# A change to a kernel

A Trainium2 kernel in raw Bass. Each change is traced through the code before it is run; then its result is given, and at the end why.

## The inputs

From the reference program:

~~~python
kernel_name = 'mk_seq_postln_d1_jaxref_r8_d602ba'
_drawn_inputs = setup_inputs
def setup_inputs(seed: int=0):
    np.random.seed(seed)
    _w = jnp.asarray
    def _L0_attn_setup():
        import jax, jax.numpy as jnp
        import numpy as np
        DIM = 128
        N_HEADS = 16
        B, T = (2, 256)
        key = jax.random.key(seed)
        ks = jax.random.split(key, 9)
        s = 1.0 / np.sqrt(DIM)
        return {'x': jax.random.normal(ks[0], (B, T, DIM), dtype=jnp.float32), 'Wq': jax.random.normal(ks[1], (DIM, DIM), dtype=jnp.float32) * s, 'bq': jnp.zeros((DIM,), dtype=jnp.float32), 'Wk': jax.random.normal(ks[2], (DIM, DIM), dtype=jnp.float32) * s, 'bk': jnp.zeros((DIM,), dtype=jnp.float32), 'Wv': jax.random.normal(ks[3], (DIM, DIM), dtype=jnp.float32) * s, 'bv': jnp.zeros((DIM,), dtype=jnp.float32), 'Wo': jax.random.normal(ks[4], (DIM, DIM), dtype=jnp.float32) * s, 'bo': jnp.zeros((DIM,), dtype=jnp.float32)}
    _L0_attn_in = _L0_attn_setup()
    def _L0_ffn_setup():
        import jax, jax.numpy as jnp
        import numpy as np
        B, S, D, E, F = (2, 128, 128, 14, 256)
        key = jax.random.key(seed)
        k0, k1, k2, k3 = jax.random.split(key, 4)
        h = jax.random.normal(k0, (B, S, D), jnp.float32)
        gate_w = jax.random.normal(k1, (E, D), jnp.float32) * 0.02
        w1 = jax.random.normal(k2, (E, D, F), jnp.float32) * (1.0 / np.sqrt(D).astype(np.float32))
        b1 = jnp.zeros((E, F), jnp.float32)
        w2 = jax.random.normal(k3, (E, F, D), jnp.float32) * (1.0 / np.sqrt(F).astype(np.float32))
        b2 = jnp.zeros((E, D), jnp.float32)
        return {'h': h, 'gate_w': gate_w, 'w1': w1, 'b1': b1, 'w2': w2, 'b2': b2}
    _L0_ffn_in = _L0_ffn_setup()
    _d = {'L0_attn_x': _L0_attn_in['x'], 'L0_attn_Wq': _L0_attn_in['Wq'], 'L0_attn_bq': _L0_attn_in['bq'], 'L0_attn_Wk': _L0_attn_in['Wk'], 'L0_attn_bk': _L0_attn_in['bk'], 'L0_attn_Wv': _L0_attn_in['Wv'], 'L0_attn_bv': _L0_attn_in['bv'], 'L0_attn_Wo': _L0_attn_in['Wo'], 'L0_attn_bo': _L0_attn_in['bo'], 'L0_ffn_gate_w': _L0_ffn_in['gate_w'], 'L0_ffn_w1': _L0_ffn_in['w1'], 'L0_ffn_b1': _L0_ffn_in['b1'], 'L0_ffn_w2': _L0_ffn_in['w2'], 'L0_ffn_b2': _L0_ffn_in['b2']}
    _x0 = _d['L0_attn_x']
    _d['L0_attn_x'] = jax.random.normal(jax.random.fold_in(jax.random.key(seed), 1), (8, 512, 128), dtype=_x0.dtype)
    del _x0
    return _d
def setup_inputs(seed=0):
    import zlib
    import numpy as np
    out = dict(_drawn_inputs(seed))
    spreads = {'L0_attn_bq': (0.0, 0.63),
     'L0_attn_bk': (0.0, 0.8),
     'L0_attn_bv': (0.0, 0.1),
     'L0_attn_bo': (0.0, 0.1),
     'L0_ffn_b1': (0.0, 0.348),
     'L0_ffn_b2': (0.0, 0.1)}
    factors = {}
    for name, (base, spread) in spreads.items():
        noise = np.random.default_rng([zlib.crc32(name.encode()), seed]).standard_normal(out[name].shape)
        drawn = base * np.exp(spread * noise) if base else spread * noise
        out[name] = jnp.asarray(drawn.astype(out[name].dtype))
    for name, factor in factors.items():
        out[name] = (out[name] * factor).astype(out[name].dtype)
    return out
~~~

## The kernel

This version passes the check below. Parts that the changes do not touch are left out, as marked.

~~~python
from contextlib import ExitStack
import concourse.bass as bass
from concourse import mybir
ALU = mybir.AluOpType
ACT = mybir.ActivationFunctionType
AX = mybir.AxisListType
F32 = mybir.dt.float32
F32R = mybir.dt.float32r
BF16 = mybir.dt.bfloat16
I32 = mybir.dt.int32
U32 = mybir.dt.uint32
def post_ln_attention_moe(nc, x, xT, WqT, bq, WkT, bk, WvT, bv, WoT, bo, gateT, w1, b1T, w2, b2, out):
    B, T, D = x.shape
    P = 128
    H = 16
    HD = D // H
    NQ = T // P
    NG = H // 4
    E, _, F = w1.shape
    FC = F // P
    NTOK = B * T
    TILES = NTOK // P
    TOPK = 2
    REG = NTOK + P
    ROW = D + 4
# ... lines 26 to 28 left out
    RING = 4
# ... lines 30 to 37 left out
    FULL = 32
# ... lines 39 to 44 left out
    NBANK = 10
    NUNIT = 5
    EB = NQ * E
    with ExitStack() as ctx:
# ... lines 49 to 63 left out
        DG = D + E
# ... lines 65 to 73 left out
        PER = NQ * TOPK * D
        side = sb("side", [P, 3 * PER])
        part = {n: side[:, T // 2 * at:T // 2 * (at + 1)].bitcast(BF16)
                for at, n in enumerate(("q_1", "q_2", "q_3", "k_1", "k_2", "k_3"))}
# ... lines 78 to 82 left out
        vst = sb("vst", [P, NQ, H, 48])
        nmax = sb("nmax", [P, NG, 16])
        nmrows = sb("nmrows", [P, 2, 32], BF16)
        probs = sb("probs", [P, 2, 2, 5 * T])
# ... lines 87 to 89 left out
        o_sb = sb("o_sb", [P, TB, 32])
# ... lines 91 to 100 left out
        x1s = [[sb(f"x1_{parity}_{choice}", [P, NQ, ROW]) for choice in ("first", "second")]
               for parity in ("even", "odd")]
        xr = sb("xr", [P, TILES * D])
# ... lines 104 to 110 left out
        rank = sb("rank", [P, NQ, E])
# ... lines 112 to 149 left out
        def fin_o(q):
            home = vst[:].rearrange("p i h w -> p (i h w)") if q < 3 else \
                side[:] if q < KNOWN else experts[:].rearrange("p e f -> p (e f)")
            at = (q % 3) * PER
# ... lines 154 to 164 left out
        psum = ctx.enter_context(nc.psum_tensor("psum", [P, 8, T], F32))
        ps_s = psum[:, 0:4, :].rearrange("p (s k) t -> p s k t", s=2)
        ps_t = psum[:, 4:6, :]
        ps_o = psum[:, 6, :]
        ps_m = psum[:, 7, :]
        S = {n: sem(n) for n in """
# ... lines 171 to 178 left out
            stats_ready aggr_ready vpe_ready rstd_ready moff_link moff_ready x1_ready x1_ids x1b_ready xr_copied
# ... lines 180 to 185 left out
        ITEMS = ("ot", "q", "k", "va", "vb", "on", "woa", "wob", "rk")
        filled = {n: sem(n + "_filled") for n in ITEMS if n not in ("ot", "on")}
        drained = {n: sem(n + "_drained") for n in ITEMS if n not in ("q", "k")}
        xs_loaded = [sem(f"xs_loaded_{r}") for r in range(STEP)]
        scattered = [sem(f"scattered_{parity}") for parity in ("even", "odd")]
        y_scattered = [sem(f"y_scattered_{r}") for r in range(STEP)]
# ... lines 192 to 234 stand in the diff
            return LINKS_POOL * min(b, KNOWN) + 2 * max(b - KNOWN, 0)
        def closing(b):
            return b == B - 1
        def last_group(b, c):
            return closing(b) and c == NG - 1
        def ahead(b, c, n):
            return b + (c + n) // NG, (c + n) % NG
        def owner(b, c, item):
# ... lines 243 to 262 stand in the diff
                body(b, b % 2)
        def multiply(eng, c):
            first = HD * (c - 1)
            eng.tensor_tensor(o_sb[:, :, first:first + 2 * HD].rearrange("p n (two d) -> p n two d", two=2),
                              ov[:].rearrange("p n (two w) -> p n two w", two=2)[:, :, :, 0:HD],
                              rz[:].unsqueeze(3).to_broadcast([P, TB, 2, HD]), ALU.mult).then_inc(S["o_ready"], 1)
        def lookup(engine, row, top, j):
            at = j if j < FULL else j - FULL
            _, found = nc.values_load_multi_w_load_instructions(
                tile_ei[j >= FULL][row:row + 1, at:at + LOOK], engines=(engine,), min_val=0, max_val=top,
# ... lines 273 to 283 left out
        def late(engine, j, n):
            first = j - lags(engine, j)[n]
# ... lines 286 to 306 left out
        def tile_live(j, count=NT):
            return 0 <= j < count
        def seg(g, j):
            h = g % 2
            at = {0: h * T, 1: 2 * T + h * T, 3: 2 * T + h * T + 3 * P, 2: 4 * T + h * 2 * P}[j]
            return at, T - P * j
        def pad_rows(eng, engine, first, end):
            eng.wait_ge(S["free_known"], 1)
            _, rows = nc.values_load_multi_w_load_instructions(
# ... lines 316 to 321 left out
        def _(sp):
# ... lines 323 to 350 left out
            def load_stacks(b, c, odd):
                if b == 0 and c == 0:
                    return
                if not (b == 0):
                    sp.wait_ge(S["st_filled"], (b - 1) * NBANK * NG + (c + 1) * NBANK)
# ... lines 356 to 363 left out
            def send_maxima(b, c):
                _, oc, n = owner(b, c, "m")
                sp.wait_ge(S["m_turned"], n + 1)
                if live(b):
                    sp.wait_ge(S["st_filled"], (b * NG + c) * NBANK + 1)
# ... lines 369 to 371 left out
            def store_part(b, name, n, odd):
# ... lines 373 to 378 left out
                first = 4 * HD if b == 0 else 0
                sp.dma_start(rows[first:P], part[f"{name}_{n}"][first:P, :].unsqueeze(1).to_broadcast(
                    [P - first, rows.shape[1], T])).then_inc(S[name + "_stored"], 16)
            def store_parts(b, name, odd):
                if name == "q" or not (b == 1):
                    for cc in range(NG):
                        taken = b if name == "q" else b - 1
                        if cc == 0:
                            taken = taken - 1
                        if not (taken == 0):
                            sp.wait_ge(qk_loaded[cc], taken * 48)
                for n in (1, 2, 3):
                    store_part(b, name, n, odd)
            def load_tiles(first, end):
                for j in range(first, end):
                    if (j - first) % LOOK == 0:
                        found = lookup(mybir.EngineType.SP, 1, DUMP, j)
                    if j >= STEP:
                        sp.wait_ge(y_scattered[j % STEP], 16 * (j // STEP))
                    sp.dma_start(xs[:, j % STEP, :], xs_dram[bass.ds(found[(j - first) % LOOK], P), :]
                                 ).then_inc(xs_loaded[j % STEP], 16)
            def body(b, odd):
                for c in range(NG):
                    nb, ncg = ahead(b, c, 3)
                    if live(nb):
# ... lines 404 to 406 left out
                    if live(owner(b, c, "m")[0]):
# ... lines 408 to 423 left out
                    if c == 3 and live(b + 2):
                        store_parts(b + 2, "k", odd)
                    if c == 1 and live(b) and live(b + 1):
                        sp.wait_ge(filled["vb"], b + 1)
                        sp.dma_start(xTv_sb[:], xT[bass.ds(b + 1, 1)].rearrange("b d t -> (b d) t")
                                     ).then_inc(S["xTv_loaded"], 16)
                    if c == 2 and live(b):
                        if not (b == 0):
                            sp.wait_ge(S["xbo_ready"], b)
                        sp.dma_start(xb[:, :, 0:D], x[bass.ds(b, 1)].rearrange("b (i p) d -> p (b i) d", p=P)
                                     ).then_inc(S["x_loaded"], 16)
                    if c == 0 and b == B:
                        sp.wait_ge(S["tables_ready"], 1)
                        for parity in range(2):
                            sp.wait_ge(scattered[parity], KNOWN // 2 * NQ * TOPK * 16)
                        load_tiles(0, STEP)
                    if c == 2 and live(b - 1):
                        sp.wait_ge(S["x1_ready"], b * NQ)
                        sp.dma_start(xr[:, bass.ds((b - 1) * T, T)].rearrange("p (i d) -> p i d", i=NQ),
                                     x1s[1 - odd][0][:, :, 0:D]).then_inc(S["xr_copied"], 16)
            for n in (1, 2, 3):
                store_part(0, "k", n, 0)
                store_part(0, "q", n, 0)
            batches(body)
            load_tiles(STEP, STEP + OUT_FIRST)
# ... lines 449 to 467 left out
            sp.wait_ge(S["pv_filled"], NG * B)
# ... lines 469 to 486 left out
        def _(pool):
# ... lines 488 to 545 left out
            def positions(b, odd):
                pool.wait_ge(drained["rk"], b + 1)
                link, n = S["place_link"], placed_by(b)
                pool.tensor_tensor(placed[:], hot[:], rank[:].unsqueeze(1).to_broadcast([P, TOPK, NQ, E]), ALU.mult
                                   ).then_inc(link, 1)
                pool.wait_ge(link, n + 1)
                pool.tensor_tensor(placed[:, :, :, 0:7], placed[:, :, :, 0:7], placed[:, :, :, 7:E], ALU.add
                                   ).then_inc(link, 1)
                pool.wait_ge(link, n + 2)
                pool.tensor_tensor(placed[:, :, :, 0:3], placed[:, :, :, 0:3], placed[:, :, :, 3:6], ALU.add
                                   ).then_inc(link, 1)
                pool.wait_ge(link, n + 3)
                pool.tensor_tensor(placed[:, :, :, 0:1], placed[:, :, :, 0:1], placed[:, :, :, 1:2], ALU.add
                                   ).then_inc(link, 1)
                pool.tensor_tensor(placed[:, :, :, 2:3], placed[:, :, :, 2:3], placed[:, :, :, 6:7], ALU.add
                                   ).then_inc(link, 1)
                pool.wait_ge(link, n + 5)
                pool.tensor_tensor(posf[:].unsqueeze(3), placed[:, :, :, 0:1], placed[:, :, :, 2:3], ALU.add
                                   ).then_inc(link, 1)
                pool.wait_ge(link, n + LINKS_POOL)
                if not (b < 2):
                    pool.wait_ge(scattered[odd], (b - odd) * (NQ * TOPK * 8))
# ... lines 568 to 584 stand in the diff
                                    (4, pr[:, 2 * T:4 * T].rearrange("p (n t) -> p n t", t=T)[:, :, 3 * P:4 * P]),
                                    (5, pr[:, 4 * T:5 * T].rearrange("p (n t) -> p n t", t=2 * P)[:, :, 0:P])):
                                pool.wait_ge(S["exp_done"], n + 5 * p + upto)
                                pool.affine_select(out=view, in_=view, compare_op=ALU.is_ge, fill=0.0, base=0,
                                                   pattern=[[0, view.shape[1]], [1, P]], channel_multiplier=-1
                                                   ).then_inc(S["masked"], 1)
                            send_rows(b, c, p, odd)
                            if closing(b) and (c, p) == (2, 0):
                                place_ids(b - 1, 1 - odd)
                            if closing(b) and (c, p) in LAST["early"]:
                                send(b - 1, 1 - odd, LAST["early"][c, p])
                            if c == 0 and p == 0 and live(b - 1):
# ... lines 597 to 608 left out
            def scale_output(b, c):
                pairs = (b * NG + c) // 2
                pool.wait_ge(S["rz_ready"], pairs + 1)
                if c == 1 and b > 0:
                    pool.wait_ge(drained["on"], b)
                multiply(pool, c)
            def add_bias(b):
                pool.wait_ge(S["x_loaded"], 16 * (b + 1))
                if not (b == 0):
                    pool.wait_ge(drained["wob"], b)
                else:
                    pool.wait_ge(S["bo_folded"], 1)
                pool.wait_ge(drained["vb"], b + 1)
                pool.tensor_tensor(xbo[:], xb[:], bo_bc[:].unsqueeze(1).to_broadcast([P, NQ, DG]),
                                   ALU.add).then_inc(S["xbo_ready"], 1)
            def place_ids(b, odd):
# ... lines 625 to 628 left out
                for k in range(TOPK):
                    pool.tensor_copy(x1s[odd][k][:, :, D:D + 1].bitcast(I32), slot[:, k, :].unsqueeze(2)
                                     ).then_inc(S["x1_ids"], 1)
                pool.wait_ge(S["x1_ids"], TOPK * (b + 1))
                pool.tensor_scalar(slot[:], slot[:], float(T * TOPK), None, ALU.add).then_inc(S["slot_ready"], 1)
            def send_rows(b, c, p, odd):
# ... lines 635 to 642 stand in the diff
                    pool.wait_ge(S["x1_ids"], TOPK * (b + 1))
                    pool.wait_ge(S["x1b_ready"], b + 1)
                for n in these:
                    k, i = n // NQ, n % NQ
                    pool.indirect_dma_start(
                        xs_dram, bass.IndirectOffsetOnAxis(pos[:, odd, k, i:i + 1], 0), x1s[odd][k][:, i, :], None,
                        bounds_check=DUMP - 1).then_inc(scattered[odd], 16)
            def put_out(first, end):
                for j in range(first, end):
                    u = j % STEP
                    pool.wait_ge(S["y_copied"], j + 1)
                    pool.indirect_dma_start(
                        o_dram, bass.IndirectOffsetOnAxis(xs[:, u, D:D + 1].bitcast(I32), 0), y_sb[:, u, :], None,
# ... lines 656 to 658 left out
            def spread(n):
                these = SPREADS[n]
                at, count = these[0], len(these)
# ... lines 662 to 673 left out
        def _(act):
            def exp_bank(b, c, k):
                n = (b * NG + c) * NBANK + k
                act.wait_ge(S["st_filled"], n + 1)
                if k == 0 and not (b * NG + c < 2):
                    act.wait_ge(S["pv_first"], b * NG + c - 1)
                if k == 2 and not (b * NG + c < 2):
                    act.wait_ge(S["pv_filled"], b * NG + c - 1)
                p, kk = k // 5, k % 5
                act.activation(probs[:, c % 2, p, kk * T:(kk + 1) * T], ps_t[:, k % 2, :], ACT.Exp,
                               scale=SCALE).then_inc(S["exp_done"], 1)
# ... lines 685 to 695 left out
            def keep_values(b, item):
                first = 0 if item == "va" else 2
                halves = ps_m[:, 0:2 * DG].rearrange("p (i w) -> p i w", i=2)
                act.wait_ge(filled[item], b + 1)
# ... lines 700 to 703 left out
                if item == "va" and not (b == 0):
                    act.wait_ge(S["xbo_ready"], b)
                act.activation(xb[:, first:first + 2, D:DG], halves[:, :, D:DG], ACT.Copy
                               ).then_inc(drained[item], 1)
            def layernorm_rows(b, rows, odd):
                if not (b < 2):
                    act.wait_ge(scattered[odd], (b - odd) * (NQ * TOPK * 8))
                    act.wait_ge(S["xr_copied"], 16 * (b - 1))
                act.wait_ge(S["moff_ready"], b + 1)
                for i in rows:
                    act.activation(x1s[odd][0][:, i, 0:D], y[:, i, 0:D], ACT.Identity, bias=moff[:, i:i + 1],
                                   scale=rstd_of(b)[:, i:i + 1]).then_inc(S["x1_ready"], 1)
# ... lines 716 to 736 stand in the diff
                        if b == B and (c, k) == (0, 0):
                            act.wait_ge(S["iota_ready"], 7)
                            act.activation(hT_sb[:, 1, 0:1], tile_no[:], ACT.Gelu)
                        if b == B:
                            for j in TAIL["act"].get((c, k), ()):
# ... lines 742 to 757 left out
            def step(j):
# ... lines 759 to 764 left out
                if tile_live(j):
# ... lines 766 to 768 left out
                    for ch in range(FC):
                        last = act.activation(hT_sb[:, j % RING, P * ch:P * ch + P], psum[:, 2 + j % 2, P * ch:P * ch + P],
                                              ACT.Gelu, bias=expert(j)[:, B1_AT + ch:B1_AT + ch + 1])
                    last.then_inc(S["gelu_done"], 1)
# ... lines 773 to 787 left out
            def scale_rows(q, rows):
                for n in rows:
                    at = xr[:, q * T + P * n:q * T + P * n + P]
# ... lines 791 to 801 left out
        def _(pe):
            def columns(out, stationary, moving, **flags):
                for g in range(4):
                    last = pe.matmul(out[32 * g:32 * g + 32], stationary[:, 32 * g:32 * g + 32], moving,
                                     skip_group_check=True, **flags)
# ... lines 807 to 811 left out
            def score_unit(b, c, u):
# ... lines 813 to 823 left out
                for x in range(2):
                    bank = ps_s[:, (c + u) % 2, x, :]
                    for t, at in UNIT_PARTS[u]:
                        first, w = TWO * t + STRIP * x, TWO * t + STRIP * (x + 1)
# ... lines 828 to 831 left out
                    masked = TWO - STRIP * x
                    t, at = UNIT_PARTS[u][-1]
                    end = at + TWO * (t + 1)
# ... lines 835 to 840 left out
                    for g in range(4):
                        last = pe.matmul(diag_blocks[32 * g:32 * g + 32], bident[:, 0:STRIP],
                                         bmask[:, 0:len(UNIT_PARTS[u]), 0:masked], start=False, stop=True,
                                         skip_group_check=True)
                    last.then_inc(S["s_filled"], 1)
            def score_bank(b, c, k):
                n = (b * NG + c) * NBANK + k
                if k == 0:
                    pe.wait_ge(S["m_rows"], 32 * (b * NG + c + 1))
                if not (n < 2):
                    pe.wait_ge(S["exp_done"], n - 1)
                pair, kk = k // 5, k % 5
                for g in (2 * pair, 2 * pair + 1):
                    for j in range(NQ):
                        at, w = seg(g, j)
                        if at // T == kk:
                            last = columns(ps_t[:, k % 2, at % T:at % T + w],
                                           kst[:, c, g % 2, pair, P * j:P * j + P],
                                           qst[:, c, pair, P * j:T], start=True, stop=True)
                            if last_group(b, c):
# ... lines 861 to 886 stand in the diff
                    pe.wait_ge(S["wq_loaded" if name == "q" else "wk_loaded"], 16)
                pe.wait_ge(S["xT_loaded"], 16 * (b + 1))
                whole_or_columns(b, bank, (wq_sb if name == "q" else wk_sb)[:], xT_sb[:], True
                                 ).then_inc(filled[name], 1)
            def take_off(b, name, n, bank):
# ... lines 892 to 894 left out
                whole_or_columns(b, bank, nident[:], part[f"{name}_{n}"][:], False
                                 ).then_inc(S[name + "_left"], 1)
            def shared(b, c, k, item, odd):
                ob, oc, n = owner(b, c, item)
# ... lines 899 to 904 stand in the diff
                    pe.wait_ge(drained[prev[0]], prev[1])
                if item in ("q", "k"):
                    if item == "k" and b == 0:
                        pe.wait_ge(S["bo_folded"], 1)
                    project(ob, item, ps_m)
                    return
                halves = ps_m[:, 0:2 * DG].rearrange("p (i w) -> p i w", i=2)
                if item in ("va", "vb"):
                    if ob == 0 and item == "va":
                        pe.wait_ge(S["weights_loaded"], 16)
                    pe.wait_ge(S["xTv_loaded"], 16 * (ob + 1))
                    for n in range(2):
                        i = n if item == "va" else n + 2
                        last = columns(halves[:, n, :], xTv_sb[:, P * i:P * i + P], wv_sb[:], start=True, stop=True)
                if item in ("woa", "wob"):
                    if closing(ob) and item == "woa":
                        pe.wait_ge(S["tables_ready"], 1)
                    pe.wait_ge(drained["on"], ob + 1)
                    for n in range(2):
                        i = n if item == "woa" else n + 2
                        last = columns(halves[:, n, :], onT_sb[:, P * i:P * i + P], wo_sb[:], start=True, stop=True)
                if item == "rk":
                    if ob == 0:
                        pe.wait_ge(S["const_ready"], 4)
                    pe.wait_ge(S["hot_ready"], ob + 1)
                    columns(ps_m[:, 0:EB], tri[:], hotb[:].rearrange("p i e -> p (i e)"), start=True, stop=False)
                    for i in range(NQ):
                        behind = NQ - i
                        last = columns(ps_m[:, E * (i + 1):EB + E].rearrange("p (n e) -> p n e", e=E), ones[:],
                                       hotb[:, i:i + 1, :].to_broadcast([P, behind, E]), start=False,
                                       stop=(i == NQ - 1))
                last.then_inc(filled[item], 1)
            def body(b, odd):
                for c in range(NG):
                    sb_, sc_ = ahead(b, c, 2)
                    pb_, pc_ = ahead(b, c, -1)
                    if b == -1 and c == 2:
                        pe.wait_ge(S["st_zeroed"], 2)
                        pe.wait_ge(S["idents_ready"], 2)
# ... lines 944 to 950 stand in the diff
                        if live(b):
                            score_bank(b, c, k)
# ... lines 953 to 958 stand in the diff
                            for j in TAIL["pe"].get((c, k), ()):
# ... lines 960 to 970 stand in the diff
            def turn_table(n):
                if n == 0:
                    pe.wait_ge(drained["rk"], B - 1)
                    pe.wait_ge(S["first_link"], FIRST_STEPS)
                else:
                    pe.wait_ge(drained["rk"], B)
# ... lines 977 to 982 left out
            def fold(part):
                if part == 0:
                    pe.wait_ge(drained["vb"], 1)
# ... lines 986 to 988 left out
                if part == 1:
                    pe.wait_ge(S["w_turned_out"], 1)
                    pe.wait_ge(S["gate_centred"], 1)
                    for n in range(2):
                        last = pe.matmul(ps_m[:, E * n:E * n + E], turned_w[:, n, :], wv_sb[:, D:DG],
                                         start=True, stop=True)
                    last.then_inc(S["gate_folded"], 1)
# ... lines 996 to 1000 left out
            def step(j):
                first, second = late("pe", j, 0), late("pe", j, 1)
                if tile_live(j):
# ... lines 1004 to 1007 left out
                    else:
                        pe.wait_ge(S["s_reduced"], NUNIT * NG * B)
                        pe.wait_ge(S["experts_loaded"], 16 * 5)
                    pe.transpose(psum[:, j % 2, 0:P], xs[:, r, 0:D], ident[:]).then_inc(S["xsT_filled"], 1)
                if tile_live(first):
                    pe.wait_ge(S["xsT_copied"], first + 1)
                    pe.wait_ge(S["w_copied"], first + 1)
                    if first >= 2:
                        pe.wait_ge(S["gelu_done"], first - 1)
                    for ch in range(FC):
                        last = pe.matmul(psum[:, 2 + first % 2, P * ch:P * ch + P], expert(first)[:, P * ch:P * ch + P],
                                         xsT[:, first % RING, :], start=True, stop=True)
                    last.then_inc(S["h_filled"], 1)
                if tile_live(second):
# ... lines 1022 to 1032 left out
                    for ch in range(FC):
                        last = pe.matmul(y_bank(second), hT_sb[:, second % RING, P * ch:P * ch + P],
# ... lines 1035 to 1037 left out
            def warm_up():
                pe.wait_ge(S["scratch_src"], 4)
                for _ in range(5):
                    pe.matmul(ps_o, filler[:, 0, 0:P], filler[:, 0, 0:T], start=True, stop=True,
                              skip_group_check=True)
# ... lines 1043 to 1095 left out
        def _(dve):
# ... lines 1097 to 1152 left out
            def reduce_unit(b, c, u):
# ... lines 1154 to 1156 left out
                for t, at in UNIT_PARTS[u]:
                    last = dve.tensor_reduce(nmax[:, c, 2 * t:2 * t + 2], ps[:, :, at:at + TWO * (t + 1)], AX.X,
                                             ALU.max, negate=True)
                last.then_inc(S["s_reduced"], 1)
            def normalise(b, c, by_dve):
                pairs = (b * NG + c) // 2
                dve.wait_ge(S["pv_filled"], b * NG + c + 1)
                if not (pairs < 1):
                    dve.wait_ge(S["o_ready"], pairs)
                dve.transpose(ov[:].rearrange("p n w -> p (n w)"), ps_o).then_inc(drained["ot"], 1)
                dve.wait_ge(drained["ot"], pairs + 1)
                halves = ov[:].rearrange("p n (two w) -> p n two w", two=2)
                dve.reciprocal(rz[:].unsqueeze(3), halves[:, :, :, HD:HD + 1]).then_inc(S["rz_ready"], 1)
                if by_dve:
                    dve.wait_ge(S["rz_ready"], pairs + 1)
                    multiply(dve, c)
            def turn_rows(b):
                if not (b == 0):
                    dve.wait_ge(filled["wob"], b)
                dve.wait_ge(S["o_ready"], NG // 2 * (b + 1))
                dve.transpose(onT_sb[:], o_sb[:].rearrange("p n w -> p (n w)")).then_inc(drained["on"], 1)
# ... lines 1178 to 1201 left out
            def last_bias():
                dve.wait_ge(S["x_loaded"], 16 * B)
                dve.wait_ge(drained["wob"], B - 1)
                dve.wait_ge(drained["vb"], B)
                dve.tensor_tensor(xbo[:], xb[:], bo_bc[:].unsqueeze(1).to_broadcast([P, NQ, DG]),
                                  ALU.add).then_inc(S["xbo_ready"], 1)
            def statistics(b, rows):
                dve.wait_ge(drained["woa" if rows[0] == 0 else "wob"], b + 1)
                for i in rows:
                    dve.bn_stats(st[:, i, :], y[:, i, 0:D]).then_inc(S["stats_ready"], 1)
# ... lines 1212 to 1215 left out
            def shared(b, c, item, odd):
# ... lines 1217 to 1222 stand in the diff
                    halves = ps_m[:, 0:2 * DG].rearrange("p (i w) -> p i w", i=2)
                    dve.wait_ge(filled[item], ob + 1)
                    if item == "woa":
                        dve.wait_ge(S["xbo_ready"], ob + 1)
                        if not (ob == 0):
                            dve.wait_ge(S["lg_link"], ob)
                    dve.tensor_tensor(y[:, first:first + 2, :], halves, xbo[:, first:first + 2, :], ALU.add
                                      ).then_inc(done, 1)
                if item == "rk":
                    dve.wait_ge(filled["rk"], ob + 1)
                    dve.wait_ge(S["top_link"], NTOP * (ob + 1))
                    dve.tensor_tensor(rank[:], ps_m[:, 0:EB].rearrange("p (i e) -> p i e", i=NQ),
                                      nxt[:].unsqueeze(1).to_broadcast([P, NQ, E]), ALU.add
                                      ).then_inc(S["rank_link"], 1)
                    dve.wait_ge(S["rank_link"], ob + 1)
                    dve.tensor_tensor(nxt[:], nxt[:], ps_m[:, EB:EB + E], ALU.add).then_inc(done, 1)
            def logits(b):
                dve.wait_ge(drained["wob"], b + 1)
# ... lines 1241 to 1246 left out
            def top_part(b, part):
                link = S["top_link"]
                if part == 0:
                    dve.wait_ge(drained["woa"], b + 1)
                    dve.wait_ge(drained["wob"], b + 1)
                    for i in range(NQ):
                        dve.max(best[:, b * NQ + i, :], y[:, i, D:DG]).then_inc(link, 1)
                if part == 1:
                    for i in range(NQ):
                        top_wait(b, i + 1)
                        dve.max_index(best_at[:, i, :], best[:, b * NQ + i, :], y[:, i, D:DG]).then_inc(link, 1)
                if part == 2:
                    top_wait(b, 2 * NQ)
                    if not (b == 0):
                        dve.wait_ge(S["place_link"], placed_by(b - 1) + 1)
                    dve.tensor_tensor(hot[:], column[:].unsqueeze(1).to_broadcast([P, TOPK, NQ, E]),
                                      best_at[:, :, 0:TOPK].rearrange("p i k -> p k i").unsqueeze(3).to_broadcast(
                                          [P, TOPK, NQ, E]), ALU.is_equal).then_inc(link, 1)
                if part == 3:
                    top_wait(b, NTOP)
                    dve.tensor_tensor(hotb[:], hot[:, 0], hot[:, 1], ALU.add).then_inc(S["hot_ready"], 1)
                if part == 4 and b == B - 1:
                    dve.wait_ge(S["lg_link"], B)
                    dve.tensor_tensor(top_v[:], best[:, :, 0:TOPK], rstd[:].unsqueeze(2).to_broadcast([P, TILES, TOPK]),
                                      ALU.mult).then_inc(link, 1)
                    top_wait(b, NTOP + 1)
                    every = lgm[:].rearrange("p (t e) -> p t e", e=E)
                    dve.tensor_tensor(every, every, top_v[:, :, 0:1].to_broadcast([P, TILES, E]),
                                      ALU.subtract).then_inc(link, 1)
                    dve.tensor_tensor(dm[:], top_v[:, :, 1], top_v[:, :, 0], ALU.subtract).then_inc(link, 1)
            def counts():
                return dve.tensor_tensor(tabs[:, 0, :], nxt[:], reg0[:], ALU.subtract)
            def tiles(table, last_part):
# ... lines 1280 to 1347 left out
            def step(j):
# ... lines 1349 to 1358 left out
                if tile_live(j):
# ... lines 1360 to 1363 left out
                    if j == WR // 2:
                        dve.wait_ge(S["st_filled"], NBANK * NG * B)
# ... lines 1366 to 1380 left out
            def rank_part(b, part, odd):
                link, n = S["place_link"], placed_by(b)
                if part == 0:
                    dve.wait_ge(S["pos_ready"], b)
                    dve.wait_ge(drained["rk"], b + 1)
# ... lines 1386 to 1395 left out
            def body(b, odd):
                for c in range(NG):
# ... lines 1398 to 1400 left out
                    sb_, sc_ = ahead(b, c, 2)
                    for k in range(NBANK):
                        if k in UNIT_AT and live(sb_):
                            reduce_unit(sb_, sc_, UNIT_AT[k])
                            if UNIT_AT[k] == NUNIT - 1:
                                split_maxima(sb_, sc_)
                        parity, ot_at, back = OT_LAST if b == B else OT_AT
                        if k == ot_at and live(ahead(b, c, back)[0]) and c % 2 == parity:
# ... lines 1409 to 1425 stand in the diff
                        if (c, k) == IDS_AT and b == B:
# ... lines 1427 to 1435 stand in the diff
                            for j in TAIL["dve"].get((c, k), ()):
# ... lines 1437 to 1443 stand in the diff
                            first_table(1)
                        if closing(b) and (c, k) == TABLE_AT[3]:
# ... lines 1446 to 1457 left out
            dve.wait_ge(S["xr_copied"], 16 * B)
            for q in range(B + 1):
# ... lines 1460 to 1464 left out
                if g >= 0:
# ... lines 1466 to 1468 left out
                    for n in range(NQ):
                        dve.bn_stats(fin_st[:, g % 2, n, :], xr[:, g * T + P * n:g * T + P * n + P]).then_inc(S["fin_moments"], 1)
# ... lines 1471 to 1519 left out
~~~

## The check

Each version is built for the chip and then run in the instruction-level simulator with its race detector on. The run must end, and the outputs must be finite and agree with the reference within bounds. A version can fail by a data race, a semaphore race, a deadlock, NaN or inf, wrong values, a read of memory that it has not written, or a refusal by the build. The simulator fills memory that was never written with NaN and refuses most reads of bytes that still belong to an earlier tile.

## Change 1, to the kernel above

~~~diff
--- before.py
+++ after.py
@@ -192,43 +192,53 @@
         o_loaded = [sem(f"o_loaded_{q}") for q in range(B)]
         out_stored = sem("out_stored")
         qk_loaded = [sem(f"qk_loaded_{c}") for c in range(NG)]
-        MISC = {
-            (0, 2): "q", (0, 9): "va",
-            (1, 1): "vb", (1, 3): "woa", (1, 5): "wob",
-            (2, 4): "rk", (3, 2): "k"}
-        PART_STEP = 2
+        PART_STEP = 3
         UNIT_AT = {1: 0, 3: 1, 5: 2, 7: 3, 9: 4}
         STRIP = 32
         TWO = 2 * STRIP
         UNIT_PARTS = ([(7, 0)], [(6, 0), (0, 7 * TWO)], [(5, 0), (1, 6 * TWO)], [(4, 0), (2, 5 * TWO)], [(3, 0)])
-        PV_AT = {4: (0,), 8: (1, 3, 2)}
-        PV_LAST = {6: (0,), 9: (1, 3, 2)}
+        PIECES = {"0a": (0, 0, T // 2), "0b": (0, T // 2, T), "1": (1, P, T), "3": (3, 3 * P, T), "2": (2, 2 * P, T)}
+        PV_AT = {3: ("0a",), 5: ("0b",), 7: ("1",), 9: ("2",)}
+        PV_NEXT = 1
+        PV_LAST = {6: ("0a", "0b"), 9: ("1", "3", "2")}
         PV_MASKS = {0: 4, 1: 4, 3: 5, 2: 6}
         PV_EXPS = {0: 7, 1: 9, 3: 9, 2: 10}
-        OT_AT = (0, 8, -1)
-        ON_AT = (1, 1)
+        OT_AT = (1, 2, -2)
         OT_LAST = (1, 0, -2)
         FOLD_AT = {0: 0, 3: 1, 6: 2}
-        SHARED_AT = {(1, 4): "woa", (1, 6): "wob", (2, 5): "rk"}
-        STATS_AT = {(1, 5): (0, 1), (1, 7): (2, 3)}
-        AGGR_AT = (1, 8)
+        STEADY = {
+            "misc": {(0, 1): "q", (0, 9): "va", (1, 1): "vb", (1, 3): "rk_late", (1, 6): "woa", (1, 8): "wob", (2, 1): "k"},
+            "on": (1, 3),
+            "shared": {(1, 4): "rk_late", (1, 6): "woa", (1, 8): "wob"},
+            "stats": {(1, 7): (0, 1), (1, 9): (2, 3)}, "aggr": (2, 0),
+            "top": {(2, 6): (0,), (3, 4): (1,)}, "top_late": {(0, 2): (2,), (0, 6): (3,)},
+            "ln": {(3, 0): (0, 1), (3, 2): (2, 3)}, "copy": (3, 6), "rank": None}
+        OPENING = dict(STEADY, misc={(0, 1): "q", (0, 9): "va", (1, 1): "vb", (3, 1): "k"})
+        CLOSING = {
+            "misc": {(0, 9): "va", (1, 1): "vb", (1, 3): "rk_late", (1, 6): "woa", (1, 8): "wob", (2, 9): "rk"},
+            "on": (1, 3),
+            "shared": {(1, 4): "rk_late", (1, 7): "woa", (1, 9): "wob", (3, 0): "rk"},
+            "stats": {(1, 8): (0, 1), (2, 0): (2, 3)}, "aggr": (2, 1),
+            "top": {(2, 1): (0,), (2, 3): (1,), (2, 4): (2,), (2, 5): (3,)}, "top_late": {(0, 2): (2,), (0, 6): (3,)},
+            "ln": {(2, 6): (0, 1), (2, 8): (2, 3)}, "copy": (3, 0), "rank": (3, 0)}
+        ENDING = {
+            "misc": {(1, 3): "woa", (1, 5): "wob", (2, 4): "rk"},
+            "on": None,
+            "shared": {(1, 4): "woa", (1, 6): "wob", (2, 5): "rk"},
+            "stats": {(1, 5): (0, 1), (1, 7): (2, 3)}, "aggr": (1, 8),
+            "top": {(1, 8): (0,), (2, 0): (1,), (2, 1): (2,), (2, 2): (3,), (3, 4): (4,)}, "top_late": {},
+            "ln": {(2, 6): (0, 1), (2, 8): (2, 3)}, "copy": (3, 1), "rank": (2, 6)}
         LOGITS_AT = (2, 2)
-        RANK_AT = (2, 6)
-        LN_AT = {(2, 6): (0, 1), (2, 8): (2, 3)}
-        TOP_AT = {(1, 8): (0,), (2, 0): (1,), (2, 1): (2,), (2, 2): (3,), (3, 4): (4,)}
         NTOP = 2 * NQ + 1
         LINKS_POOL = 6
         LAST = {
-            "ln": {(2, 4): (0, 1), (2, 6): (2, 3)},
-            "copy": (2, 8),
-            "scatter": {(0, 0): (2,), (0, 1): (3, 4), (1, 0): (5, 6), (1, 1): (7,)},
+            "scatter": {(1, 1): (0, 1), (2, 0): (2, 3, 4, 5), (2, 1): (6, 7)},
             "early": {(2, 1): range(TOPK * NQ)}}
         TABLE_AT = ((2, 0), (3, 0), (3, 7), (3, 8))
         BIAS_AT = (0, 3)
         IDS_AT = (0, 4)
         OFFSET_AT = (2, 1)
-        SCATTER_NEXT = {(3, 1): (0, 1)}
-        SCATTER_AT = {(0, 0): (2,), (0, 1): (3,), (1, 0): (4,), (1, 1): (5,), (2, 0): (6,), (2, 1): (7,)}
+        SCATTER_AT = {(1, 1): (0,), (2, 0): (1, 2), (2, 1): (3,), (3, 0): (4, 5), (3, 1): (6, 7)}
         def live(b):
             return 0 <= b < B
         def placed_by(b):
@@ -243,20 +253,17 @@
             if item == "m":
                 bb, cc = ahead(b, c, 1)
                 return bb, cc, bb * NG + cc
-            bb = b + {"q": 1, "k": 2, "va": 0, "vb": 0}.get(item, -1)
+            bb = b + {"q": 1, "k": 2, "va": 0, "vb": 0, "rk_late": -2}.get(item, -1)
             return bb, None, bb
-        ORDER = sorted(MISC)
+        def plan(b):
+            return OPENING if b < 1 else ENDING if b == B else CLOSING if closing(b) else STEADY
+        PRODUCTS = [(bb, at, plan(bb)["misc"][at]) for bb in range(-1, B + 1) for at in sorted(plan(bb)["misc"])]
         def before(b, c, k):
-            n = ORDER.index((c, k))
-            bb = b
-            for _ in range(3 * len(ORDER)):
-                n -= 1
-                if n < 0:
-                    n, bb = len(ORDER) - 1, bb - 1
-                item = MISC[ORDER[n]]
-                ob, _, count = owner(bb, ORDER[n][0], item)
+            n = PRODUCTS.index((b, (c, k), plan(b)["misc"][c, k]))
+            for bb, at, item in reversed(PRODUCTS[:n]):
+                ob, _, count = owner(bb, at[0], item)
                 if live(ob):
-                    return item, count + 1
+                    return item.removesuffix("_late"), count + 1
             return None
         def batches(body):
             for b in range(-1, B + 1):
@@ -568,17 +575,17 @@
                 pool.tensor_copy(pos[:, odd, :, :], posf[:]).then_inc(S["pos_ready"], 1)
             def body(b, odd):
                 for c in range(NG):
-                    if c == 3 and live(b) and live(b - 1) and not closing(b):
-                        positions(b - 1, 1 - odd)
                     if live(b):
                         n = (b * NG + c) * NBANK
                         for p in range(2):
-                            if p == 1 and c == 0 and live(b - 1):
+                            if p == 0 and c == 1 and live(b - 1):
                                 scale_output(b - 1, 3)
-                            if p == 1 and c == 2 and not closing(b):
+                            if p == 0 and c == 3 and not closing(b):
                                 scale_output(b, 1)
-                            if c == 1 and p == 1 and live(b - 1):
+                            if c == 2 and p == (0 if closing(b) else 1) and live(b - 1):
                                 reciprocal_spread(b - 1)
+                            if c == 1 and p == 1 and live(b - 2) and b < B:
+                                positions(b - 2, odd)
                             pr = probs[:, c % 2, p, :]
                             for upto, view in () if last_group(b, c) else (
                                     (4, pr[:, 0:4 * T].rearrange("p (n t) -> p n t", t=T)[:, :, 0:P]),
@@ -635,8 +642,6 @@
                 at = LAST["scatter"] if closing(b) else SCATTER_AT
                 if (c, p) in at and live(b - 2):
                     send(b - 2, odd, at[c, p])
-                if (c, p) in SCATTER_NEXT and live(b - 1) and not closing(b):
-                    send(b - 1, 1 - odd, SCATTER_NEXT[c, p])
             def send(b, odd, these):
                 if 0 in these:
                     pool.wait_ge(S["pos_ready"], b + 1)
@@ -716,21 +721,22 @@
             def body(b, odd):
                 for c in range(NG):
                     for k in range(NBANK):
-                        item = MISC.get((c, k - 1) if k else (c - 1, NBANK - 1))
+                        misc = plan(b)["misc"]
+                        item = misc.get((c, k - 1) if k else (c - 1, NBANK - 1))
                         if item in ("va", "vb") and live(owner(b, c, item)[0]):
                             keep_values(owner(b, c, item)[0], item)
                         for name in ("q", "k"):
                             for n in (1, 2, 3):
-                                if MISC.get((c, k - 1 - PART_STEP * (n - 1))) == name:
+                                if misc.get((c, k - 1 - PART_STEP * (n - 1))) == name:
                                     ob = owner(b, c, name)[0]
                                     if live(ob) and not (ob == 0):
                                         take_part(ob, name, n, ps_m)
                         if live(b):
                             exp_bank(b, c, k)
-                        ln_at = LAST["ln"] if closing(b) else LN_AT
+                        ln_at = plan(b)["ln"]
                         if (c, k) in ln_at and live(b - 1):
                             layernorm_rows(b - 1, ln_at[c, k], 1 - odd)
-                        if (c, k) == (LAST["copy"] if closing(b) else (3, 1)) and live(b - 1):
+                        if (c, k) == plan(b)["copy"] and live(b - 1):
                             act.wait_ge(S["x1_ready"], NQ * b)
                             act.activation(x1s[1 - odd][1][:, :, 0:D], x1s[1 - odd][0][:, :, 0:D], ACT.Copy
                                            ).then_inc(S["x1b_ready"], 1)
@@ -861,26 +867,28 @@
                                 last = columns(ps_t[:, k % 2, at % T:at % T + P], bmask[:, 0, :], bident[:],
                                                start=False, stop=True)
                 last.then_inc(S["st_filled"], 1)
-            def pv(b, c, tiles):
+            def pv(b, c, pieces):
                 n = b * NG + c
                 if last_group(b, c):
-                    pe.wait_ge(S["exp_done"], NBANK * n + max(PV_EXPS[j] for j in tiles))
+                    pe.wait_ge(S["exp_done"], NBANK * n + max(PV_EXPS[PIECES[piece][0]] for piece in pieces))
                 else:
-                    pe.wait_ge(S["masked"], 6 * n + max(PV_MASKS[j] for j in tiles))
-                if 0 in tiles:
+                    pe.wait_ge(S["masked"], 6 * n + max(PV_MASKS[PIECES[piece][0]] for piece in pieces))
+                if "0a" in pieces:
                     pe.wait_ge(drained["vb"], b + 1)
                     if c % 2 == 0 and n >= 2:
                         pe.wait_ge(drained["ot"], n // 2)
-                for j in tiles:
+                for piece in pieces:
+                    j, first, end = PIECES[piece]
                     for g in range(4):
-                        at, w = seg(g, j)
+                        at = seg(g, j)[0] - P * j
                         own = 16 - 16 * (c % 2)
-                        last = pe.matmul(ps_o[32 * g:32 * g + 32, P * j:T], vst[:, j, 4 * c + g, own:own + 32],
-                                         probs[:, c % 2, g // 2, at:at + w], start=(j == 0 and c % 2 == 0),
-                                         stop=(j == 2 and c % 2 == 1), skip_group_check=True)
-                    if j == 0:
+                        last = pe.matmul(ps_o[32 * g:32 * g + 32, first:end], vst[:, j, 4 * c + g, own:own + 32],
+                                         probs[:, c % 2, g // 2, at + first:at + end],
+                                         start=(piece == "0a" and c % 2 == 0), stop=(j == 3 and c % 2 == 1),
+                                         skip_group_check=True)
+                    if piece == "0b":
                         last.then_inc(S["pv_first"], 1)
-                if 2 in tiles:
+                if "3" in pieces:
                     last.then_inc(S["pv_filled"], 1)
             def project(b, name, bank):
                 if b == 0:
@@ -899,6 +907,7 @@
                 if not live(ob) or (item in ("q", "k") and ob == 0):
                     return
                 prev = before(b, c, k)
+                item = item.removesuffix("_late")
                 if prev is not None and prev[0] in ("q", "k"):
                     pe.wait_ge(S[prev[0] + "_parts"], 3 * prev[1])
                 elif prev is not None:
@@ -944,7 +953,7 @@
                         pe.wait_ge(S["masks_ready"], 8)
                     waiting = (b, c) == (-1, 3)
                     if waiting:
-                        shared(b, c, 2, "k", odd)
+                        shared(b, c, 1, "k", odd)
                     for k in range(NBANK):
                         if k in UNIT_AT and live(sb_):
                             score_unit(sb_, sc_, UNIT_AT[k])
@@ -953,6 +962,8 @@
                         pv_at = PV_LAST if b == B else PV_AT
                         if k in pv_at and live(pb_):
                             pv(pb_, pc_, pv_at[k])
+                        if k == PV_NEXT and live(ahead(b, c, -2)[0]) and not last_group(*ahead(b, c, -2)):
+                            pv(*ahead(b, c, -2), ("3",))
                         if (b, c) == (0, 2) and k in FOLD_AT:
                             fold(FOLD_AT[k])
                         if b == B:
@@ -960,11 +971,12 @@
                                 step(j)
                         if closing(b) and (c, k) == TABLE_AT[2]:
                             turn_table(0)
-                        if (c, k) in MISC and not (waiting and MISC[c, k] == "k"):
-                            shared(b, c, k, MISC[c, k], odd)
+                        misc = plan(b)["misc"]
+                        if (c, k) in misc and not (waiting and misc[c, k] == "k"):
+                            shared(b, c, k, misc[c, k], odd)
                         for name in ("q", "k"):
                             for n in (1, 2):
-                                if MISC.get((c, k - PART_STEP * n)) == name:
+                                if misc.get((c, k - PART_STEP * n)) == name:
                                     ob = owner(b, c, name)[0]
                                     if live(ob) and not (ob == 0):
                                         take_off(ob, name, n, ps_m)
@@ -1217,6 +1229,7 @@
                 ob, oc, n = owner(b, c, item)
                 if not live(ob):
                     return
+                item = item.removesuffix("_late")
                 done = drained[item]
                 if item in ("woa", "wob"):
                     first = 0 if item == "woa" else 2
@@ -1409,17 +1422,17 @@
                             normalise(*ahead(b, c, back), b == B or closing(b) and c > 0)
                             if b == B:
                                 turn_rows(b - 1)
-                        if (c, k) == ON_AT and live(b) and live(b - 1):
+                        if (c, k) == plan(b)["on"] and live(b - 1):
                             turn_rows(b - 1)
                         if (b, c) == (0, 2) and k - 1 in FOLD_AT:
                             fold(FOLD_AT[k - 1])
-                        if (c, k) in SHARED_AT:
-                            shared(b, c, SHARED_AT[c, k], odd)
-                        if (c, k) in STATS_AT and live(b - 1):
-                            statistics(b - 1, STATS_AT[c, k])
-                        if (c, k) == AGGR_AT and live(b - 1):
+                        if (c, k) in plan(b)["shared"]:
+                            shared(b, c, plan(b)["shared"][c, k], odd)
+                        if (c, k) in plan(b)["stats"] and live(b - 1):
+                            statistics(b - 1, plan(b)["stats"][c, k])
+                        if (c, k) == plan(b)["aggr"] and live(b - 1):
                             aggregates(b - 1)
-                        if (c, k) == AGGR_AT and b == B:
+                        if (c, k) == plan(b)["aggr"] and b == B:
                             last_variance()
                         if (c, k) == OFFSET_AT and b == B:
                             last_offset()
@@ -1427,9 +1440,12 @@
                             last_ids()
                         if (c, k) == LOGITS_AT and b == B:
                             logits(b - 1)
-                        if (c, k) in TOP_AT and live(b - 1):
-                            for part in TOP_AT[c, k]:
+                        if (c, k) in plan(b)["top"] and live(b - 1):
+                            for part in plan(b)["top"][c, k]:
                                 top_part(b - 1, part)
+                        if (c, k) in plan(b)["top_late"] and live(b - 2):
+                            for part in plan(b)["top_late"][c, k]:
+                                top_part(b - 2, part)
                         if b == B and (c, k) == BIAS_AT:
                             last_bias()
                         if b == B:
@@ -1437,7 +1453,7 @@
                                 step(j)
                         if closing(b) and (c, k) == TABLE_AT[0]:
                             first_table(0)
-                        if (c, k) == RANK_AT and live(b - 1) and b >= B - 1:
+                        if (c, k) == plan(b)["rank"] and live(b - 1):
                             for n in range(3):
                                 rank_part(b - 1, n, 1 - odd)
                         if closing(b) and (c, k) == TABLE_AT[1]:
~~~

### Trace

**1. The diff, hunk by hunk.**
- Constants: per-phase plans OPENING/STEADY/CLOSING/ENDING replace `MISC`, `SHARED_AT`, `TOP_AT` and the like. `OT_AT` goes from `(0, 8, -1)` to `(1, 2, -2)`, `PART_STEP` is 3, PV is cut into pieces, and the scatter tables move.
- `owner` and `before`: a `rk_late` item with offset -2, and the predecessor in `ps_m` found from `PRODUCTS`.
- Pool body: `scale_output` moves to p 0 of c 1 and c 3, `positions` handles batch b-2, and `SCATTER_NEXT` goes.
- ACT body: plan lookups for values, parts, layer norm and copy.
- PE `pv`: pieces into `ps_o`, semaphores `pv_first` and `pv_filled`. PE body: `PV_NEXT` and plan lookups.
- DVE: `_late` suffix, plan lookups, `top_late`. The `normalise(...)` call is unchanged.

Sizes: B=8, NG=4, NQ=4, T=512. Closing is b=7 and the ending is b=8.

**2. Does `before` name the right last user of `ps_m`?** At b=-1 the early call now uses k=1, and `(-1, (3, 1), "k")` is in `PRODUCTS`. Its predecessor is q of batch 0, so the wait is `q_parts` 3. At b=0, q of batch 1 waits `k_parts` 6. At b=1, `rk_late` owns -1 and is skipped on both sides, so woa follows vb. In closing, rk of batch 6 follows wob of batch 6. `owner` is called before `removesuffix`, so -2 is used. The q parts run on PE at k 1, 4, 7 and on ACT at 2, 5, 8, and va comes at 9. The bank order holds.

**3. Are all rank products made once?** `rk_late` at b=2..7 gives batches 0..5, closing `rk` gives 6, and ending gives 7. `positions(b - 2, odd)` with `b < B` gives 0..5, and `rank_part` gives 6 and 7, since STEADY has rank None. Complete.

**4. Can `hot`, `hotb`, `rank` or `top_link` be overrun?** Batch b-2's late parts at (0,2) and (0,6) precede batch b-1's part 0 at (2,6), so `top_link` still rises by 9 per batch in order. Part 2 waits `placed_by(b - 1) + 1`, the increment of the Pool multiply that reads both `hot` and `rank`; that wait precedes the next `rank` write. DVE waits `filled["rk"]` at (1,4) before `hotb` is rewritten at the next (0,6). In closing, part 3 of batch 6 at (2,5) comes after (1,4) too.

**5. Is the PV split sound?** Only "0a" of an even group has start. The Trainium skill's PSUM page says such a matmul clears the bank's bits in its quadrants, and a later one without it overwrites where the bit is clear. "0b" therefore overwrites columns 256..511, and the later pieces add. Piece "3" of group n runs at k=1 two groups later, before the next 0a at k=3. The 0a wait for n=4, `drained["ot"]` 2, is met by DVE's `normalise` at (1,2), which needs `pv_filled` 4, raised by PE at (1,1). There is no cycle. Probs: ACT at k=2 waits `pv_filled` n-1, and pieces 1, 2 and 3 live in banks 2..4 of each half, while k 0 and 1 wait `pv_first`. The second half's k 5 and later follow. The order is covered.

**6. Who multiplies each output pair?** Middle trip, b=3: DVE at (1,2) normalises `ahead(3,1,-2)` = (2,3), with `by_dve` false. Pool at c 1, p 0 runs `scale_output(2, 3)`: one increment of `o_ready`. At (3,2) DVE normalises (3,1), and Pool at c 3, p 0 scales it: one again. Each pair has one writer.

**7. The same in closing, b=7.** The flag is `b == B or closing(b) and c > 0`. Before the change the calls fell on c=0 and c=2. At c=0 the flag was false and Pool scaled (6,3). At c=2 it was true and Pool was kept out by `not closing(b)`. With `OT_AT = (1, 2, -2)` the calls fall on c=1 and c=3. At c=1 the flag is now True for (6,3), so DVE runs `multiply(dve, 3)`. Does Pool still do it? Its condition is `if p == 0 and c == 1 and live(b - 1):`; live(6) is true and there is no closing exclusion, so `scale_output(6, 3)` runs too. For (7,1) at c=3, `not closing(b)` still keeps Pool out.

**8. Does anything order the two multiplies?** Here pairs = 27 // 2 = 13. DVE waits `rz_ready` 14 and Pool waits `rz_ready` 14: the same increment. Both then write `o_sb[:, :, 16:32]`, reading `ov` and `rz`. Pool's other wait, `drained["on"]`, applies only for c == 1, and here c is 3. Neither waits for the other's `o_ready`. The equal values do not order the writes.

**9. What follows?** `turn_rows(6)` at (1,3) waits `o_ready` 14. Thirteen increments came before, and either engine's can be the 14th. So DVE may transpose `o_sb` while Pool is still writing it. The same wait is also one that different increments can meet. The later `normalise(7, 1)` waits `o_ready` 14 and rewrites `ov`, which a late Pool multiply may still read. No threshold becomes unreachable, because the extra increment only raises the count.

**10. Can the run reach b=7?** Layer norm of b-1 at (3,0) waits for scatters of b-3, sent during body b-1 at (1,1) to (3,1). SP's `x1_ready` wait at c=2 comes after that c's `send_maxima` in the body, so (b,3) can score. In closing, Pool's early send at (2,1) waits for DVE's rank part at (3,0) and ACT's copy at (3,0). Pool's masks for c=2 are issued before it, so PE can continue into c=3. DVE has no score units there, and `rank_part` 0 waits `pos_ready` 6, given at Pool's (1,1). No printed line blocks the way. The insides of `first_table` and `aggregates` are left out.

**11. Weighing.** The double multiply of (6,3) is on every schedule. It is two unordered writes of the same SBUF columns by Pool and DVE, or a DVE transpose read beside Pool's write. The semaphore ambiguity on `o_ready` arises from the same fault, but the accesses to `o_sb` meet before their completion increments matter. Values would be equal if the timing were kind, so wrong numbers are less likely to be the first report. The forecast is a data race on `o_sb` in the closing batch.

Verdict before the run: it fails with a data race (chance of passing: 5 in 100).

### Result

The version failed with a data race.

~~~text
RaceCondition: Single-core race (core 0)
WRITE(o_sb) without proper synchronization with prior op WRITE(o_sb) which is DVE instruction #506, but this WRITE is only synchronized with DVE instructions through #505.
Prior Instruction I-13871 : DVE TensorTensor wait:S[rz_ready]>=14 out=[dt.float32@o_sb_set+16:[[512, 128], [32, 16], [1, 16]]] in=[dt.float32@ov_set:[[512, 128], [16, 32], [1, 8]], dt.float32@rz_set:[[32, 128], [1, 32], [0, 8]]] op=AluOpType.mult  update:S[o_ready]++1
Current Instruction I-2182 :  PL TensorTensor wait:S[rz_ready]>=14 out=[dt.float32@o_sb_set+16:[[512, 128], [32, 16], [1, 16]]] in=[dt.float32@ov_set:[[512, 128], [16, 32], [1, 8]], dt.float32@rz_set:[[32, 128], [1, 32], [0, 8]]] op=AluOpType.mult  update:S[o_ready]++1
~~~

## Trying a fix

Step 7 found it: I-13871 is `multiply(dve, 3)` and I-2182 is Pool's `scale_output(6, 3)`, both waiting `rz_ready` 14. The moved `OT_AT` made `c > 0` true for this pair. The flag must be true only at c=3, where Pool is excluded.

~~~diff
--- before.py
+++ after.py
@@ -1420,5 +1420,5 @@
                         parity, ot_at, back = OT_LAST if b == B else OT_AT
                         if k == ot_at and live(ahead(b, c, back)[0]) and c % 2 == parity:
-                            normalise(*ahead(b, c, back), b == B or closing(b) and c > 0)
+                            normalise(*ahead(b, c, back), b == B or closing(b) and c > 1)
                             if b == B:
                                 turn_rows(b - 1)
~~~

In closing, Pool alone multiplies (6,3) and DVE alone (7,1). `o_ready` reaches 14, 15 and 16 once each, so `turn_rows(6)` and `normalise(7, 1)` wait for Pool's real completion. Pool's multiply precedes its c=1 masks, as in the steady batches, so no new cycle appears. The remaining risk is a second fault behind the first: the late rank work, the moved scatters or left-out waits. The printed orders recount cleanly, so passing is more likely than not. Chance of passing: 75 in 100.

The patched version passed the check.

By the printed conditions each pair now has one writer, and the pass shows that the late ranks and moved scatters hid no second fault that this check reports; the patched version was not run on a chip. The patch cures the fault and keeps the whole change. Excluding closing from Pool's c=1 call would also leave one writer. "The flag must be true only at c=3" holds for closing alone: at `b == B` it is true at c=1.

## Why change 1 failed

Two engines may write the same bytes only if one write is ordered after the other's completion, directly or through a chain of waits; waiting for one common producer orders neither write. The race report shows this. Before the change the calls fell on c=0 and c=2, where `c > 0` was right.

The two writes carry equal values, but the extra increment could harm a chip: sixteen pairs give 17, so `turn_rows(7)`, which waits 16, can pass before the last DVE multiply has landed. The Trainium skill's Vector page says that the drain between two Vector instructions does not make such an unguarded same-engine read safe, and reports stale reads measured for other instructions. This case was not run on a chip.

The trace in hindsight. The forecast was right, and steps 7 and 8 decided it. One claim in step 9 is false: "rewrites `ov`, which a late Pool multiply may still read". `normalise(7, 1)` also waits `pv_filled` 30, and the products of (7,1) wait `masked` from 6 * 29 + 4 = 178. Pool issues those masks after its multiply, and each core works in order. Step 9's ambiguity on `o_ready` is real and was not reported; the patched version lacks it, since each pair is multiplied once. The step missed that `turn_rows(7)` can pass early. Step 10 rested partly on left-out lines. The first run stopped at a race between two instructions of the closing batch, so that batch was reached; that nothing after them deadlocks is shown only by the patched version, which ran to its end.

To carry over. When a call shared between two engines is moved to other loop positions, recompute for each special batch which engine's condition is true, and check that each unit of work still has the one writer and the one increment that the waits count on.
